# A change to a kernel

A Trainium2 kernel in raw Bass. Each change is traced through the code before it is run; then its result is given, and at the end why.

## The inputs

From the reference program:

~~~python
kernel_name = 'mk_flamingo_gated_d4_seqx_r8_41e615'
~~~

The reference program's inputs, by name, type and shape:

~~~text
x: float32 [4, 256, 256]
ctx_1024: float32 [4, 256, 128]
fside_BxSx2_0: float32 [4, 256, 2]
fside_BxS2xS2_0: float32 [4, 256, 256]
g_xattn: float32 [4]
g_ffn: float32 [4]
L0_xattn_in_proj_w: float32 [256, 128]
L0_xattn_conv_w: float32 [256, 4]
L0_xattn_conv_b: float32 [256]
L0_xattn_x_proj_w: float32 [40, 256]
L0_xattn_dt_proj_w: float32 [256, 8]
L0_xattn_dt_proj_b: float32 [256]
L0_xattn_A_log: float32 [256, 16]
L0_xattn_D: float32 [256]
L0_ffn_A: float32 [8, 64, 256]
L0_ffn_B: float32 [8, 256, 64]
L0_ffn_Wr: float32 [8, 256]
L0_ffn_br: float32 [8]
L1_xattn_Wq: float32 [256, 2048]
L1_xattn_Wk: float32 [128, 2048]
L1_xattn_Wv: float32 [128, 2048]
L1_xattn_Wo: float32 [2048, 256]
L1_xattn_gq: float32 [128]
L1_xattn_gk: float32 [128]
L1_ffn_w_gate: float32 [1024, 256]
L1_ffn_w_up: float32 [1024, 256]
L1_ffn_w_down: float32 [256, 1024]
L2_xattn_Wq: float32 [256, 256]
L2_xattn_Wkv: float32 [128, 512]
L2_xattn_Wout: float32 [256, 256]
L2_xattn_bout: float32 [256]
L2_ffn_gate_w: float32 [8, 256]
L2_ffn_w_up: float32 [8, 1024, 256]
L2_ffn_w_down: float32 [8, 256, 512]
L3_ffn_gate_w: float32 [256, 768]
L3_ffn_up_w: float32 [256, 768]
L3_ffn_down_w: float32 [768, 256]
L3_ffn_gate_scale: float32 [768]
L3_ffn_up_scale: float32 [768]
L3_ffn_down_scale: float32 [256]
~~~

## The kernel

This version passes the check below. Parts that the changes do not touch are left out, as marked.

~~~python
from contextlib import ExitStack
import numpy as np
import concourse.bass as bass
from concourse import mybir
ALU = mybir.AluOpType
ACT = mybir.ActivationFunctionType
AX = mybir.AxisListType
F32 = mybir.dt.float32
BF16 = mybir.dt.bfloat16
F16 = mybir.dt.float16
P = 128
NB, SEQ, DM = 4, 256, 256
# ... lines 13 to 29 left out
class Core:
    def __init__(self, nc, ctx, dram):
# ... lines 32 to 34 left out
        self.xn = sb("xn", [P, NT, DM])
# ... lines 36 to 41 left out
        self.ones = sb("ones", [P, P])
        self.eps = sb("eps", [P, 1])
        self.gates = sb("gates", [P, 8])
        self.bank = ctx.enter_context(nc.psum_tensor("bank", [P, 8, HALF], F32))
# ... lines 46 to 79 left out
class Stage:
    def __init__(self, core, name):
        self.core, self.nc, self.name = core, core.nc, name
# ... lines 83 to 98 left out
        self.core.semaphores.append(self.nc.alloc_semaphore(name=f"{self.name}_{name}"))
        return self.core.semaphores[-1]
    def norm_vector(self, dve, complete=None):
# ... lines 102 to 111 left out
        for h, tiles in enumerate(halves):
# ... lines 113 to 116 left out
            for t in tiles:
                dve.tensor_scalar(c.xn[:, t, :], c.X[:, t, :], c.meanvar[:, t, 0:1], c.rstd[:, t:t + 1],
                                  ALU.subtract, ALU.mult).then_inc(self.xn_ready, 1)
    def norm_tensor(self, pe):
        c = self.core
        for t in range(NT):
            pe.wait_ge(self.xn_ready, t + 1)
            for k in range(DC):
                last = pe.transpose(c.bank[:, 2 * k + t // 4, (t % 4) * P:(t % 4 + 1) * P],
                                    c.xn[:, t, k * P:(k + 1) * P], c.ident[:, :])
# ... lines 127 to 153 left out
def stage_ssm(core):
# ... lines 155 to 162 left out
    with core.stage("ssm") as s:
# ... lines 164 to 194 left out
        S = {n: s.sem(n) for n in names}
        b_in = [s.sem(f"b_in{r}") for r in range(NROW)]
        bank = core.bank
# ... lines 198 to 200 left out
        with nc.Block() as block:
# ... lines 202 to 284 left out
            def _(act):
# ... lines 286 to 330 left out
                act.activation(silu_z[:, :, :], core.xn[:, :, :], ACT.Silu).then_inc(S["silu_z_done"], 1)
# ... lines 332 to 359 left out
            def _(dve):
# ... lines 361 to 365 left out
                dve.memset(core.ones[:, :], 1.0).then_inc(S["set_up"], 1)
# ... lines 367 to 436 left out
def one_hot_max(dve, s, chain, e, m, rank8, rank, top, hot):
    wide = lambda a: a.unsqueeze(2).to_broadcast([P, NT, 8])
# ... lines 439 to 442 left out
def stage_lora_moe(core):
# ... lines 444 to 447 left out
    with core.stage("lora") as s:
# ... lines 449 to 465 left out
        core.vo_in = s.sem("vo_in")
# ... lines 467 to 471 left out
        bank = core.bank
        lgp = bank[:, 4, 0:2 * P].rearrange("p (h j r) -> p j h r", h=2, j=4)[:, :, :, 0:NE]
        gate = core.gates[:, 4:5]
        with nc.Block() as block:
# ... lines 476 to 495 left out
            def _(pe):
# ... lines 497 to 532 left out
                for t in range(NT):
# ... lines 534 to 536 left out
                    if t == 5:
                        pe.wait_ge(weighed, 7)
                        pe.matmul(bank[:, 7, 0:12], core.ones[:, :], sizes[:, :], start=True, stop=True).then_inc(sizes_out, 1)
                    if t >= 1:
                        out(t - 1)
                    if t == 3:
                        pe.wait_ge(sums, 3)
                        pe.matmul(bank[:, 7, 0:3], core.ones[:, :], rowsum[:, :], start=True, stop=True).then_inc(sums_out, 1)
# ... lines 545 to 596 left out
            def _(dve):
# ... lines 598 to 603 left out
                wide = lambda a: a.unsqueeze(2).to_broadcast([P, NT, NE])
                mid = lambda a: a.unsqueeze(1).to_broadcast([P, NT, NE])
                dve.wait_ge(loaded, 5 * 16)
                dve.wait_ge(logits, 1)
                chain(dve.tensor_tensor(lg[:, :, :].rearrange("p (j h) e -> p j h e", h=2), lgp,
                                        bias[:, :].unsqueeze(1).unsqueeze(1).to_broadcast([P, NT // 2, 2, NE]), ALU.add))
# ... lines 610 to 635 left out
                for t in range(NT):
# ... lines 637 to 639 left out
                    dve.tensor_tensor(hm[:, t % 2, :].rearrange("p (e r) -> p e r", r=RANK),
                                      bank[:, t % 2, :].rearrange("p (e r) -> p e r", r=RANK),
                                      hot[:, t, :].unsqueeze(2).to_broadcast([P, NE, RANK]), ALU.mult).then_inc(masked, 1)
# ... lines 643 to 667 left out
def stage_attention_16(core):
# ... lines 669 to 674 left out
    with core.stage("a16") as s:
        keys, wvo, wk, ctxT, c_half = core.keys, core.wvo, core.wk_half, core.ctxT_half, core.c_half
        xn_half = core.xnT[:, :, :].rearrange("p c n -> p (c n)").bitcast(F16).rearrange("p (a c n) -> p a c n", a=2, c=DC)
        vo_half = [s.sb("vo_hi", [P, NH, DM], F16)[:, :, :],
                   core.xn[:, :, :].rearrange("p t n -> p (t n)").bitcast(F16).rearrange("p (h n) -> p h n", h=NH)]
# ... lines 680 to 703 left out
        S = {n: s.sem(n) for n in names}
        bank = core.bank
# ... lines 706 to 717 left out
        with nc.Block() as block:
# ... lines 719 to 732 left out
            def _(pe):
# ... lines 734 to 740 left out
                def turn_xn(h):
                    pe.wait_ge(S["vo_ready"], (6, 8)[h])
                    for t in range(4 * h, 4 * h + 4):
                        pe.wait_ge(s.xn_ready, t + 1)
                        for c in range(DC):
                            last = pe.transpose(bank[:, XN_BANK[2 * c + h], (t % 4) * P:(t % 4 + 1) * P],
                                                core.xn[:, t, c * P:(c + 1) * P], core.ident[:, :])
# ... lines 748 to 758 left out
                def sums_of(g):
                    pe.wait_ge(S["k_squared"], 4 * g + 4)
                    await_count(pe, S["k_logs"], g)
                    for j in range(4):
                        last = pe.matmul(bank[32 * j:32 * (j + 1), 7, :], core.ones[:, 0:32], k_sq[:, g % 2, :, j * SEQ:(j + 1) * SEQ],
# ... lines 764 to 782 left out
                def query_sums(n, p):
                    pe.wait_ge(S["q_squared"], n + 1)
                    for j in range(4):
                        last = pe.matmul(bank[32 * j:32 * (j + 1), q_bank(n, p), 0:P], core.ones[:, 0:32],
# ... lines 787 to 808 left out
                for g in range(2, PAIRS):
# ... lines 810 to 821 left out
                    if g == 3:
                        pe.wait_ge(S["vo_topped"], 1)
                        pe.wait_ge(S["k_logs"], 3)
                        pe.matmul(bank[:, 7, 0:1], core.ones[:, :], vo_top[:, :], start=True, stop=True).then_inc(S["vo_sum"], 1)
# ... lines 826 to 871 left out
                def keep_busy(n):
                    for _ in range(n):
                        pe.matmul(bank[:, 0, :], wk[:, 0, 0, :], ctxT[:, 0, 0:HALF], start=True, stop=True)
# ... lines 875 to 898 left out
                keep_busy(6)
                turn(0, 0)
                keep_busy(4)
# ... lines 902 to 1048 left out
            def _(pool):
# ... lines 1050 to 1055 left out
                def query_high(n, p):
                    pool.wait_ge(wq_loaded[p], 8 * n + (16 - 8 * p))
                    await_count(pool, S["q_done"], n - 1)
                    pool.tensor_tensor(wq[:, p, 0, :], wq_in[:, p, :], core.half_scale[:, 2:3].to_broadcast([P, DC * HD]), ALU.mult
# ... lines 1060 to 1072 left out
                def normalise(n, j):
                    i = 2 * n + j
                    pool.wait_ge(S["inv_ready"], i + 1)
                    pool.tensor_tensor(prob[:, j, :, :], prob[:, j, :, :],
                                       inverse[:, j, :].unsqueeze(2).to_broadcast([P, 2, SEQ]), ALU.mult
# ... lines 1078 to 1268 left out
def stage_bitnet(core):
# ... lines 1270 to 1275 left out
    with core.stage("bit") as s:
# ... lines 1277 to 1302 left out
        bank = core.bank
# ... lines 1304 to 1306 left out
        with nc.Block() as block:
# ... lines 1308 to 1449 left out
            def _(dve):
# ... lines 1451 to 1462 left out
                def quantize(h, tiles):
# ... lines 1464 to 1467 left out
                    for t in tiles:
                        dve.tensor_scalar(core.xn[:, t, :], core.X[:, t, :], core.meanvar[:, t, 0:1], core.rstd[:, t:t + 1],
                                          ALU.subtract, ALU.mult).then_inc(s.xn_ready, 1)
                    dve.wait_ge(s.xn_ready, tiles[-1] + 1)
                    chain(dve.tensor_reduce(amax[:, cols], core.xn[:, cols, :], AX.X, ALU.max, apply_absolute_value=True))
# ... lines 1473 to 1475 left out
                    for t in tiles[0::2]:
                        for u in (t, t + 1):
                            dve.tensor_scalar(shifted[:, u % 2, :], core.xn[:, u, :], qscale[:, u:u + 1], ROUND,
# ... lines 1479 to 1523 left out
def stage_attention_32(core):
# ... lines 1525 to 1544 left out
    with core.stage("a32") as s:
# ... lines 1546 to 1572 left out
        S = {n: s.sem(n) for n in names}
        placed = [s.sem(f"placed{k}") for k in range(NSH)]
        bank = core.bank
# ... lines 1576 to 1583 left out
        with nc.Block() as block:
# ... lines 1585 to 1604 left out
            def _(pe):
                s.norm_tensor(pe)
                pe.wait_ge(S["tall_ready"], 1)
                pe.matmul(bank[:, 7, 0:2], core.ones[:, :], bound[:, :], start=True, stop=True).then_inc(S["bounded"], 1)
# ... lines 1609 to 1632 left out
                def keep_busy(n, into):
                    for _ in range(n):
                        pe.matmul(bank[:, into, :], k_stack[:, 0, 0:P], k_stack[:, 0, 0:HALF], start=True, stop=True)
# ... lines 1636 to 1638 left out
                for t in range(NT):
                    if t + 3 < NT:
                        project(t + 3)
                    if t >= NT - 2:
# ... lines 1643 to 1645 left out
                        keep_busy(5, 0)
                    turn(t)
                keep_busy(3, 0)
# ... lines 1649 to 1713 left out
                for f in range(AHEAD):
                    for p in range(2):
# ... lines 1716 to 1718 left out
                        if 2 * f + p >= 1:
                            keep_busy(3, 7)
                for f in range(NSTEP):
# ... lines 1722 to 1729 left out
                    if f < 2:
                        keep_busy(4, 6)
# ... lines 1732 to 1738 left out
                    if f < 2:
                        keep_busy(4, 6)
# ... lines 1741 to 1772 left out
            def _(act):
# ... lines 1774 to 1784 left out
                def high(t):
# ... lines 1786 to 1788 left out
                    for k in range(2):
# ... lines 1790 to 1792 left out
                        last = act.copy(dst, src.unsqueeze(2).to_broadcast([P, NH, 2, HD]))
# ... lines 1794 to 1845 left out
            def _(pool):
# ... lines 1847 to 1873 left out
                pool.tensor_tensor(core.X[:, :, :], core.X[:, :, :], bout[:, :].unsqueeze(1).to_broadcast([P, NT, DM]), ALU.add
                                   ).then_inc(S["bias_added"], 1)
            @block.vector
            def _(dve):
# ... lines 1878 to 1922 left out
                wide = lambda a: a.unsqueeze(2).to_broadcast([P, 2, NH, a.shape[-1]])
# ... lines 1924 to 1952 left out
                def normalise(f):
# ... lines 1954 to 1958 left out
                    dve.tensor_tensor(attn[:, 2 * b:2 * b + 2, u * ROWS:(u + 1) * ROWS].rearrange("p q (h n) -> p q h n", n=HD),
                                      turned[:, :, :, 0:HD],
                                      inverse[:, f % 2, :, :].unsqueeze(3).to_broadcast([P, 2, QUAD, HD]), ALU.mult
# ... lines 1962 to 1987 left out
def stage_moe(core):
# ... lines 1989 to 1997 left out
    with core.stage("moe") as s:
# ... lines 1999 to 2005 left out
        before, ones_h = s.sb("before", [P, P], BF16), s.sb("ones_h", [P, P], BF16)
# ... lines 2007 to 2040 left out
        core.x_back = [s.sem(f"x_back{h}") for h in range(2)]
# ... lines 2042 to 2044 left out
        bank = core.bank
# ... lines 2046 to 2054 left out
        with nc.Block() as block:
# ... lines 2056 to 2086 left out
            def _(pe):
# ... lines 2088 to 2103 left out
                for t in range(NT - 1):
                    pe.matmul(rankp[:, t + 1:NT, :], ones_h[:, :],
                              chosen[:, t:t + 1, :].to_broadcast([P, NT - 1 - t, NE]),
# ... lines 2107 to 2157 left out
                def keep_busy(n):
                    for _ in range(n):
                        pe.matmul(bank[:, 4, :], core.ident[:, :], core.xnT[:, 0, 0:HALF], start=True, stop=True)
                keep_busy(4)
# ... lines 2162 to 2177 left out
            def _(act):
# ... lines 2179 to 2181 left out
                act.dma_start(xn_rows[0:NTOK, :].rearrange("(t p) n -> p t n", p=P), core.xn[:, :, :]).then_inc(xn_stored, 16)
# ... lines 2183 to 2270 left out
            def _(dve):
# ... lines 2272 to 2277 left out
                wide = lambda a: a.unsqueeze(2).to_broadcast([P, NT, NE])
                ranks = rank8[:, :].unsqueeze(1).to_broadcast([P, NT, NE])
# ... lines 2280 to 2308 left out
                chain(dve.scalar_tensor_tensor(place[:, :, :], bases[:, :].unsqueeze(1).to_broadcast([P, NT, NE]), float(P),
# ... lines 2310 to 2319 left out
                for part in halves:
                    dve.tensor_tensor(in_row[:, part, :], row_number[:, :].unsqueeze(1).to_broadcast([P, PAIRS // 2, P]),
                                      row_f[:, part].unsqueeze(2).to_broadcast([P, PAIRS // 2, P]), ALU.is_equal
                                      ).then_inc(rows_known, 1)
                    if part is halves[0]:
                        chain(dve.tensor_tensor(in_tile[:, :, :], number[:, :, 0].unsqueeze(1).to_broadcast([P, PAIRS, NTILE]),
                                                tile_f[:, :].unsqueeze(2).to_broadcast([P, PAIRS, NTILE]), ALU.is_equal))
                    dve.tensor_tensor(tagged[:, part, :, :],
                                      in_tile[:, part, :].unsqueeze(2).to_broadcast([P, PAIRS // 2, TAGS, NTILE]),
                                      values[:, part, :].unsqueeze(3).to_broadcast([P, PAIRS // 2, TAGS, NTILE]), ALU.mult
                                      ).then_inc(tags_ready, 1)
                chain(dve.tensor_tensor(past[:, :, :], number[:, :, :], ends[:, :].unsqueeze(1).to_broadcast([P, NTILE, NE]),
# ... lines 2332 to 2358 left out
                    w, k = fp_step(i)
                    if w < 3 and k == 2:
                        dve.wait_ge(fp_in, 16 * (w + 1))
                        dve.tensor_scalar(fp_low[:, :], fp_w[:, :], 240.0, -240.0, ALU.min, ALU.max, saturate=False
                                          ).then_inc(low_done, 1)
                    if w < 3 and k == 3:
                        dve.wait_ge(low_done, w + 1)
                        chain(dve.tensor_copy(core.rounded_w[w][:, :], fp_low[:, :]))
                    if w < 3 and k == 4:
                        dve.wait_ge(doubled, w + 1)
                        dve.wait_ge(large_known, w + 1)
                        dve.copy_predicated(core.rounded_w[w][:, :], fp_large[:, :], twice(w)).then_inc(rounded, 1)
                    if w == 3 and k < 2:
                        turned = (w_turn[:, :, :].rearrange("p c (b n) -> p (c b) n", b=NB),
                                  ctx_turn[:, :].rearrange("p (b n) -> p b n", b=NB))[k]
                        dve.wait_ge(turn_in, 2 * 16)
                        chain(dve.tensor_reduce(core.amax_w[k][:, :], turned, AX.X, ALU.max, apply_absolute_value=True))
                        chain(dve.tensor_scalar(core.amax_w[k][:, :], core.amax_w[k][:, :], SQ_EPS, None, ALU.max))
                        dve.reciprocal(core.amax_w[k][:, :], core.amax_w[k][:, :])
                    if w == 3 and k == 2:
                        dve.wait_ge(scales_in, 3 * 16)
                        for g in (core.gs, core.us):
                            dve.tensor_scalar(g[:, :], g[:, :], 1.0 / X_SCALE, None, ALU.mult)
                for i in range(NTILE):
                    mix(i)
                    if i >= 2:
                        bring_y(i - 2)
                    round_step(i)
                bring_y(NTILE - 2)
                bring_y(NTILE - 1)
def stage_smooth_quant(core):
    nc, d = core.nc, core.dram
    EPS, QMAX = 1e-6, 127.0
    CHUNKS = (DC, 1)
    with core.stage("sq") as s:
        wide = lambda r: CHUNKS[r] * P
        w_nat = [s.sb("w_nat", [P, NT, DM]), s.sb("ctx_nat", [P, NT, CTX])]
        a_nat = s.sb("a_nat", [P, NT, CTX])
        x_nat = [core.xn, a_nat]
        amax_x = [s.sb(f"amax_x{r}", [P, CHUNKS[r] * NB]) for r in range(2)]
        amax_w = core.amax_w
        smooth = [s.sb(f"smooth{r}", [P, CHUNKS[r] * NB]) for r in range(2)]
        inverse = [s.sb(f"inverse{r}", [P, CHUNKS[r] * NB]) for r in range(2)]
        diag = s.sb("diag", [P, NT, P])
        diag_inv = s.sb("diag_inv", [P, NT, P])
        shift = s.sb("shift", [P, 1])
        x_mult = [s.sb(f"x_mult{r}", [P, NT]) for r in range(2)]
        w_mult = [s.sb(f"w_mult{r}", [P, NT]) for r in range(2)]
        x_scale = [s.sb(f"x_scale{r}", [P, NT]) for r in range(2)]
        w_scale = [s.sb(f"w_scale{r}", [P, NT]) for r in range(2)]
        w_scale_row = [s.sb(f"w_scale_row{r}", [P, NTOK]) for r in range(2)]
        xq = [s.sb(f"xq{r}", [P, NT, wide(r)], BF16) for r in range(2)]
        wq = [s.sb(f"wq{r}", [P, NT, wide(r)], BF16) for r in range(2)]
        xqT = [s.sb(f"xqT{r}", [P, CHUNKS[r], NTOK], BF16) for r in range(2)]
        wqT = [s.sb(f"wqT{r}", [P, CHUNKS[r], NTOK], BF16) for r in range(2)]
        hidden = s.sb("hidden", [P, NT, DM])
        silu = s.sb("silu", [P, NT, CTX])
        w_in, c_in, step, shift_ready = s.sem("w_in"), s.sem("c_in"), s.sem("step"), s.sem("shift_ready")
        both = lambda n: [s.sem(f"{n}{r}") for r in range(2)]
        ratio, root, diag_s, row_s, diag_w, row_w, rowcopy_w = (both(n) for n in (
            "ratio", "root", "diag_s", "row_s", "diag_w", "row_w", "rowcopy_w"))
        x_scaled, x_shifted, x_int, x_turned, x_back = (both(f"x_{n}") for n in ("scaled", "shifted", "int", "turned", "back"))
        w_scaled, w_shifted, w_int, w_turned, w_back = (both(f"w_{n}") for n in ("scaled", "shifted", "int", "turned", "back"))
        product, used = both("product"), both("used")
        silu_done, a_ready, a_turned, times = (s.sem(n) for n in (
            "silu_done", "a_ready", "a_turned", "times"))
        bank = core.bank
        gate = core.gates[:, 3:4]
        shape = lambda a: a.rearrange("p (b i) n -> p b i n", b=NB)
        tiles = lambda h: slice(NT // 2 * h, NT // 2 * (h + 1))
        def rows(r, first, h):
            flat = bank[:, first + h, :] if r == 0 else bank[:, first, h * SEQ:(h + 1) * SEQ]
            return flat.rearrange("p (b n) -> p b n", b=2).unsqueeze(2).to_broadcast([P, 2, 2, wide(r)])
        half_bf = lambda b: bank[:, b, :].bitcast(BF16)
        XB, WB = ((4, 5), (6,)), ((6, 7), (7,))
        with nc.Block() as block:
            @block.sync
            def _(sp):
                sp.wait_ge(core.x_back[1], 16)
                sp.dma_start(w_nat[0][:, :, :], d["l3x_w"].rearrange("(t p) n -> p t n", p=P)).then_inc(w_in, 16)
                sp.dma_start(w_nat[1][:, :, :], d["ctx"].rearrange("(t p) n -> p t n", p=P)).then_inc(c_in, 16)
# ... lines 2440 to 2445 stand in the diff
                        pe.matmul(bank[:, first + h, :], core.ones[:, :], factors[:, 4 * h:4 * h + 4, :],
                                  start=True, stop=True).then_inc(row_s[r], 1)
                def turn_ints(r, ints, dst, banks, h):
                    pe.wait_ge(ints[r], h + 1)
                    for c in range(CHUNKS[r]):
                        for t in range(NT // 2 * h, NT // 2 * (h + 1)):
                            last = pe.transpose(half_bf(banks[r][c])[:, t * P:(t + 1) * P],
                                                dst[r][:, t, c * P:(c + 1) * P], core.identh[:, :])
                    return last
                def scale_row(r, h):
                    pe.wait_ge(diag_w[r], h + 1)
                    pe.matmul(bank[:, 2 + h, :], core.ones[:, :], diag[:, 4 * h:4 * h + 4, :], start=True, stop=True
                              ).then_inc(row_w[r], 1)
                def multiply(r, t):
                    if t >= 2:
                        pe.wait_ge(used[r], t - 1)
                    for c in range(CHUNKS[r]):
                        last = pe.matmul(bank[:, t % 2, 0:DM], xqT[r][:, c, t * P:(t + 1) * P],
                                         wqT[r][:, c, t // 2 * DM:(t // 2 + 1) * DM], start=c == 0, stop=c == CHUNKS[r] - 1)
# ... lines 2465 to 2474 stand in the diff
                        last = turn_ints(r, w_int, wq, WB, h)
                    last.then_inc(w_turned[r], 1)
                    pe.wait_ge(x_back[r], 1)
                    pe.wait_ge(w_back[r], C)
                    multiply(r, 0)
                    multiply(r, 1)
                    scale_row(r, 1)
                    for t in range(2, NT):
                        multiply(r, t)
                quantised(0)
                for h in range(2):
                    pe.wait_ge(a_ready, h + 1)
                    for t in range(4):
                        last = pe.transpose(bank[:, 4 + h, t * P:(t + 1) * P], a_nat[:, 4 * h + t, :], core.ident[:, :])
                    last.then_inc(a_turned, 1)
                quantised(1)
            @block.scalar
            def _(act):
                s.norm_root(act)
                def shifted(nat, mult, ready, done, h):
                    act.wait_ge(ready, h + 1)
                    for t in range(NT // 2 * h, NT // 2 * (h + 1)):
                        last = act.activation(nat[:, t, :], nat[:, t, :], ACT.Identity, scale=mult[:, t:t + 1], bias=shift[:, 0:1])
                    last.then_inc(done, 1)
                def scale_row(r, h):
                    act.wait_ge(row_w[r], h + 1)
                    act.activation(w_scale_row[r][:, h * HALF:(h + 1) * HALF], bank[:, 2 + h, :], ACT.Copy,
                                   scale=1.0 if r == 0 else gate).then_inc(rowcopy_w[r], 1)
                def quantised(r):
                    act.wait_ge(ratio[r], 1)
                    act.activation(smooth[r][:, :], amax_x[r][:, :], ACT.Sqrt).then_inc(root[r], 1)
                    for h in range(2):
                        shifted(x_nat[r], x_mult[r], x_scaled[r], x_shifted[r], h)
                    for h in range(2):
                        shifted(w_nat[r], w_mult[r], w_scaled[r], w_shifted[r], h)
                    act.wait_ge(x_turned[r], 1)
                    act.copy(xqT[r][:, :, :], half_bf_banks(XB[r])).then_inc(x_back[r], 1)
                    scale_row(r, 0)
                    act.wait_ge(w_turned[r], 1)
                    act.copy(wqT[r][:, 0, :], half_bf(WB[r][0])).then_inc(w_back[r], 1)
                    scale_row(r, 1)
                half_bf_banks = lambda bs: bank[:, bs[0]:bs[-1] + 1, :].bitcast(BF16)
                act.wait_ge(shift_ready, 1)
                quantised(0)
                act.preload_act_table_set("silu_and_others")
                for h in range(2):
                    act.wait_ge(used[0], NT // 2 * (h + 1))
                    act.activation(silu[:, tiles(h), :], hidden[:, tiles(h), 0:CTX], ACT.Silu).then_inc(silu_done, 1)
                act.preload_act_table_set("sqrt_and_others")
                quantised(1)
            @block.gpsimd
            def _(pool):
                pool.memset(shift[:, :], ROUND).then_inc(shift_ready, 1)
                for t in range(NT):
                    pool.wait_ge(used[1], t + 1)
                    pool.tensor_tensor(core.X[:, t, :], core.X[:, t, :], hidden[:, t, :], ALU.add).then_inc(times, 1)
            @block.vector
            def _(dve):
                steps = [0]
                def chain(ins):
                    steps[0] += 1
                    ins.then_inc(step, 1)
                    dve.wait_ge(step, steps[0])
                def diagonals(dst, blocks, column):
                    for k in blocks:
                        last = dve.tensor_scalar(dst[:, k, :], core.ident[:, :], column(k), None, ALU.mult)
                    return last
                def scale_part(r, first, nat, scale, mult, done, count, h):
                    dve.wait_ge(row_s[r], count + min(h, CHUNKS[r] - 1) + 1)
                    chain(dve.tensor_tensor(shape(nat[:, tiles(h), :]), shape(nat[:, tiles(h), :]), rows(r, first, h), ALU.mult))
                    chain(dve.tensor_reduce(scale[:, tiles(h)], nat[:, tiles(h), :], AX.X, ALU.max, apply_absolute_value=True))
                    chain(dve.tensor_scalar(scale[:, tiles(h)], scale[:, tiles(h)], EPS, 1.0 / QMAX, ALU.max, ALU.mult))
                    dve.reciprocal(mult[:, tiles(h)], scale[:, tiles(h)]).then_inc(done, 1)
                def integers(nat, shifted, dst, done, h):
                    dve.wait_ge(shifted, h + 1)
                    dve.tensor_scalar(dst[:, tiles(h), :], nat[:, tiles(h), :], ROUND, QMAX, ALU.subtract, ALU.min).then_inc(done, 1)
                def quantised(r):
                    C = CHUNKS[r]
                    chain(dve.tensor_scalar(amax_x[r][:, :], amax_x[r][:, :], EPS, None, ALU.max))
                    dve.tensor_tensor(amax_x[r][:, :], amax_x[r][:, :], amax_w[r][:, :], ALU.mult).then_inc(ratio[r], 1)
                    dve.wait_ge(root[r], 1)
                    chain(dve.tensor_scalar(smooth[r][:, :], smooth[r][:, :], EPS, None, ALU.max))
                    chain(dve.reciprocal(inverse[r][:, :], smooth[r][:, :]))
                    at = lambda k: slice((k % C) * NB + k // C, (k % C) * NB + k // C + 1)
                    for dst, values in ((diag_inv, inverse[r]), (diag, smooth[r])):
                        for h in range(C):
                            diagonals(dst, range(4 * h, 4 * h + 4), lambda k: values[:, at(k)]).then_inc(diag_s[r], 1)
                    x = lambda h: scale_part(r, 2, x_nat[r], x_scale[r], x_mult[r], x_scaled[r], 0, h)
                    w = lambda h: scale_part(r, 0, w_nat[r], w_scale[r], w_mult[r], w_scaled[r], C, h)
                    x(0)
                    x(1)
                    dve.wait_ge((w_in, c_in)[r], 16)
                    w(0)
# ... lines 2568 to 2621 left out
        bank = core.bank
# ... lines 2623 to 2722 left out
        core = Core(nc, ctx, dram)
# ... lines 2724 to 2786 left out
def _constants(np):
    eye = np.eye(P, dtype=np.float32)
    h = np.ones((1, 1), np.float32)
# ... lines 2790 to 2795 left out
    return {"row_of_ones": np.ones(32 * SEQ, bf16), "row_of_zeros": np.zeros(32 * SEQ, bf16),
# ... lines 2797 to 2815 left out
~~~

## The check

Each version is built for the chip and then run in the instruction-level simulator with its race detector on. The run must end, and the outputs must be finite and agree with the reference within bounds. A version can fail by a data race, a semaphore race, a deadlock, NaN or inf, wrong values, a read of memory that it has not written, or a refusal by the build. The simulator fills memory that was never written with NaN and refuses most reads of bytes that still belong to an earlier tile. The race detector takes semaphore waits and drains, with what follows from them, as order. Queue order serves between TensorE's matmuls and transposes, except in the row-tile case below; on another engine it does not order a compute instruction's write after an earlier compute instruction's read, whatever the distance. It also counts as data races, when nothing orders them, two engines on one PSUM bank and 32-partition quadrant, reads included; two matmuls from different row tiles of one tiling mode into one bank and quadrant; and two Pool instructions in which different Q7 cores both read or both write the same 16 partitions, the cores being counted from each operand's start partition. A wait on an engine's compute instruction covers its earlier compute instructions. Most reads of SBUF or PSUM bytes last written under another tensor's name are refused, padding included.

## Change 1, to the kernel above

~~~diff
--- before.py
+++ after.py
@@ -2440,6 +2440,9 @@
             @block.tensor
             def _(pe):
                 s.norm_tensor(pe)
+                def keep_busy(n):
+                    for _ in range(n):
+                        pe.matmul(bank[:, 7, 0:DM], core.ones[:, :], core.xn[:, 0, :], start=True, stop=True)
                 def spread(r, first, factors, ready, count):
                     for h in range(CHUNKS[r]):
                         pe.wait_ge(ready, count + h + 1)
@@ -2465,10 +2468,14 @@
                     last.then_inc(product[r], 1)
                 def quantised(r):
                     C = CHUNKS[r]
+                    keep_busy((7, 5)[r])
                     spread(r, 2, diag_inv, diag_s[r], 0)
                     spread(r, 0, diag, diag_s[r], C)
+                    keep_busy((12, 8)[r])
                     for h in range(2):
                         last = turn_ints(r, x_int, xq, XB, h)
+                        if h == 0:
+                            keep_busy((3, 2)[r])
                     last.then_inc(x_turned[r], 1)
                     scale_row(r, 0)
                     for h in range(2):
~~~

### Trace

1. The diff, hunk by hunk.
   - Hunk 1 defines `keep_busy(n)`: n matmuls into `bank[:, 7, 0:DM]`, stationary `core.ones`, moving `core.xn[:, 0, :]`, with no wait and no increment.
   - Hunk 2a adds `keep_busy((7, 5)[r])` before the first `spread`.
   - Hunk 2b adds `keep_busy((12, 8)[r])` after the second `spread`, before the x transposes.
   - Hunk 2c adds `keep_busy((3, 2)[r])` between the h=0 and h=1 transposes.
   - No semaphore count, tensor or allocation changes.

2. Operand legality. `ones` is [128,128] and `xn[:, 0, :]` is [128,256], both allocated by `sb` without a dtype argument, and already used together with fp32 `bank` in matmuls and transposes. The output is 256 fp32, or 1 KiB of one 2 KiB bank. `start=True` clears the written-bits of all of bank 7, so any open group there would matter. None is open: the other printed writers of bank 7 in this stage are transposes, which accumulate nothing. The operands are acceptable.

3. Are the bytes written before the first read? `core.ones` is set by `dve.memset(core.ones[:, :], 1.0)` in an earlier stage. `core.xn[:, 0, :]` is written under the name `xn` by `norm_vector`, and `norm_tensor` executes `pe.wait_ge(self.xn_ready, t + 1)` for every t before any `keep_busy`. Closed.

4. Bank 7 conflicts. `norm_tensor` uses banks `2 * k + t // 4`, which are 0 to 3. For r=0, `spread` uses 2,3 then 0,1; `XB[0]` is 4,5 and `WB[0]` is 6,7.
   - In r=0 all three bursts precede the w transposes into 7 on the same queue, where TensorE order serves. The reader of bank 7 comes only after `w_turned[0]`.
   - In r=1 the first burst of 5 follows `pe.wait_ge(w_back[r], C)` with C=2 from r=0, which stands before `multiply(0, 0)`. The ACT copy of bank 6 supplies one increment; the other copy is left out, but the count of 2 requires it.
   - `WB[1]` is 7 and is filled after the r=1 bursts. No conflict appears.

5. Burst of 7, r=0, against writers of `xn`. DVE first overwrites `xn` in `scale_part`, after `dve.wait_ge(row_s[r], count + min(h, CHUNKS[r] - 1) + 1)`, which is `row_s[0] >= 1` for x(0). The increment is on the first `spread` matmul, issued after the seven dummies. The check says a wait on an engine's compute instruction covers its earlier compute instructions, so these reads are ordered before the write.

6. Burst of 12, r=0. PE order is: spread (waits `diag_s[0]` 1, 2; raises `row_s[0]` to 1, 2), spread (waits 3, 4; raises to 3, 4), then twelve reads of `core.xn[:, 0, :]`. On DVE, `x(0)` calls `scale_part(0, 2, core.xn, ..., 0, 0)`, whose wait is `row_s[0] >= 1`. It then runs `chain(dve.tensor_tensor(shape(nat[:, tiles(h), :]), shape(nat[:, tiles(h), :]), rows(r, first, h), ALU.mult))`, with `tiles(0)` = 0:4, so it writes `xn[:, 0, :]` in place.
   Does anything order the two? DVE needs only value 1, met by a matmul before the burst, so it does not wait for the dummies. PE's last wait before the burst is `diag_s[0] >= 4`. The fourth `diagonals` increment precedes `x(0)` in DVE's stream, so that wait says nothing about `x(0)`. The next PE wait, `pe.wait_ge(ints[r], h + 1)`, comes after the burst. The read and the write are unordered both ways.

7. The same burst against ACT. `shifted` for h=0 waits `x_scaled[0] >= 1`, from DVE's reciprocal, and rewrites `nat[:, 0, :]` in place with Identity. No link in that chain covers the twelve matmuls either, which gives a second unordered pair on the same bytes.

8. Burst of 3, r=0. It follows `x_int[0] >= 1`. DVE's `integers(h=0)` waits for ACT's `x_shifted[0] >= 1`, which covers the last printed writes of tile 0. These reads are ordered after those writers. In r=1 `x_nat[1]` is `a_nat`, so the printed code writes no `xn` there, and the r=1 bursts of 5, 8 and 2 read settled bytes.

9. Values and progress. Bank 7's dummy result is never read, being overwritten by transposes before use, so outputs would not change. No wait was added, so no deadlock arises and no increment count moves.

10. Weighing. The only fault found is the r=0 burst of 12, which reads `core.xn[:, 0, :]` while DVE, released by `row_s[0] >= 1`, and then ACT rewrite those bytes in place. It does not hinge on timing, since no semaphore path joins the two sides, and no omitted line sits between the printed spreads, burst and x waits. The forecast is a data race reported on SBUF `xn`.

Verdict before the run: it fails with a data race (chance of passing: 3 in 100).

### Result

The version failed with a data race.

~~~text
RaceCondition: Single-core race (core 0)
READ(xn) without proper synchronization with prior op WRITE(xn) which is DVE instruction #1275, but this READ is only synchronized with DVE instructions through #1274.
Prior Instruction I-10559 : DVE TensorTensor wait:S[sq_row_s0]>=1 out=[dt.float32@xn_set:[[2048, 128], [1, 1024]]] in=[dt.float32@xn_set:[[2048, 128], [1, 1024]], dt.float32@bank_set+1024:[[4096, 128], [256, 2], [0, 2], [1, 256]]] op=AluOpType.mult  update:S[sq_step]++1
Current Instruction I-10245 :  PE Matmult out=[dt.float32@bank_set+3584:[[4096, 128], [1, 256]]] in=[dt.float32@xn_set:[[2048, 128], [1, 256]], dt.float32@ones_set:[[128, 128], [1, 128]]] start_tensor_calc=True stop_tensor_calc=True tile_size=(128, 128) tile_position=(0, 0) 
~~~

## Trying a fix

Step 6 found this. The message's DVE #1275 (I-10559, waiting for `sq_row_s0` >= 1) is its `x(0)` in-place multiply of `xn`; the `PE Matmult` I-10245, into bank 7, is one of its twelve dummies. The repair needs a moving operand that stays unchanged throughout, which removes step 7's pair too.

~~~diff
--- before.py
+++ after.py
@@ -2442,6 +2442,6 @@
                 s.norm_tensor(pe)
                 def keep_busy(n):
-                    for _ in range(n):
-                        pe.matmul(bank[:, 7, 0:DM], core.ones[:, :], core.xn[:, 0, :], start=True, stop=True)
+                    for _ in range(2 * n):
+                        pe.matmul(bank[:, 7, 0:P], core.ones[:, :], core.ones[:, :], start=True, stop=True)
                 def spread(r, first, factors, ready, count):
                     for h in range(CHUNKS[r]):
~~~

The dummies now read only `core.ones`, which no printed line of this stage writes, so neither DVE nor ACT can collide with them in SBUF. Twice as many matmuls of 128 columns keep the streamed columns of each burst. No wait, count or allocation moves. What remains is a bank 7 access in a left-out line, such as the second copy of `wqT[0]`, but `w_back` reaching 2 likely covers it; a pass is expected. Chance of passing: 93 in 100.

The patched version passed the check.

The run confirms that the race on `xn` is gone and that no second fault lay behind it in the simulator; the patched version was not run on a chip. The patch cures the fault: the dummies no longer touch the rewritten bytes. It adds no wait and keeps every burst, giving up only the 256-column matmul for two of 128. The forecast's "likely covers it" leans on a left-out copy. No other place needs mending.

## Why change 1 failed

The deciding rule is the check's own: semaphore waits, drains and what follows from them order two engines. Of PE's own instructions, a wait on one covers only what PE issued up to it.

Before the change, the last printed PE reads of `xn` in this stage were the `norm_tensor` transposes. They stand ahead of both spreads, so the wait on `row_s` covered them.

By the code, only the checker objects. The dummy product goes to bank 7, which the w transposes overwrite before any copy reads it. A mixed old and new `xn` value would reach no output, and a read does not disturb DVE's write. Not run on a chip.

The trace in hindsight. The forecast before the first run was right, and by the real cause: step 6 decided it, and the message bears it out.

Step 7's second pair, ACT's in-place `shifted` against the same burst, follows from the code but was not reported; the patched version lacks it, since its dummies no longer read `xn`. Step 4 leaned on a left-out copy for the second `w_back` increment, and step 8 on left-out calls of `integers`; the passing run reports no conflict on bank 7, but shows neither line. Step 9's point that bank 7's dummy result is never used is what makes the race harmless to the outputs.

To carry over. When filler matmuls are added without waits, check their source operands as well as their target bank: find every write of the source on another engine, and ask whether waits order it either before the filler, as with the burst of 3, or after it. An increment from an instruction issued before the filler does not order a later write after the filler.
